# A change to a kernel

A Trainium2 kernel in raw Bass. Each change is traced through the code before it is run; then its result is given, and at the end why.

## The inputs

From the reference program:

~~~python
kernel_name = 'mk_flamingo_gated_d1_seqx_r2_81eb84'
~~~

The reference program's inputs, by name, type and shape:

~~~text
x: float32 [8, 512, 512]
ctx_1024: float32 [8, 512, 512]
g_xattn: float32 [1]
g_ffn: float32 [1]
L0_xattn_Wq_c: float32 [512, 512]
L0_xattn_bq_c: float32 [512]
L0_xattn_Wk_s: float32 [512, 512]
L0_xattn_bk_s: float32 [512]
L0_xattn_Wv_s: float32 [512, 512]
L0_xattn_bv_s: float32 [512]
L0_xattn_Wq_s: float32 [512, 512]
L0_xattn_bq_s: float32 [512]
L0_xattn_Wk_c: float32 [512, 512]
L0_xattn_bk_c: float32 [512]
L0_xattn_Wv_c: float32 [512, 512]
L0_xattn_bv_c: float32 [512]
L0_xattn_Wg: float32 [512, 1024]
L0_xattn_bg: float32 [512]
L0_ffn_router_w: float32 [512, 8]
L0_ffn_router_b: float32 [8]
L0_ffn_expert_w: float32 [8, 512, 512]
L0_ffn_expert_b: float32 [8, 512]
~~~

## The kernel

This version passes the check below. Parts that the changes do not touch are left out, as marked.

~~~python
from contextlib import ExitStack
import concourse.bass as bass
from concourse import mybir
from concourse.alu_op_type import AluOpType as ALU
F32 = mybir.dt.float32
F32R = mybir.dt.float32r
BF16 = mybir.dt.bfloat16
I32 = mybir.dt.int32
ACT = mybir.ActivationFunctionType
AX = mybir.AxisListType.X
P = 128
B, L, H, E = 8, 512, 512, 8
C = H // P
T = L // P
N = B * L
SCALE = float(H) ** -0.5
EPS = 1e-5
HI, LO = 0, 1
PASSES = ((HI, HI), (HI, LO), (LO, HI))
TILES = (N + E * (P - 1)) // P
SLOTS = E * N + TILES * P
TURN, BUFS = 6, 3
TURNS = -(-TILES // TURN)
EARLY_TURNS = ((B - 1) * L - E * (P - 1)) // P // TURN
EARLY = TURN * EARLY_TURNS
STAGED = 3
FILLS = 5
ROWX = H + 4
PARTS = 3
A_X, A_C, CT, XT, WV_S, WV_C, WG_C, WG_S = range(8)
# ... lines 31 to 33 left out
    def __init__(self, sync, scalar, vector, gpsimd, tensor):
        self.sync, self.scalar, self.vector, self.gpsimd, self.tensor = sync, scalar, vector, gpsimd, tensor
def f32(ap):
    return ap.bitcast(F32)
def gated_attention_and_experts(nc, x, ctx_in, g_xattn, g_ffn, Wq_c, bq_c, Wk_s, bk_s, Wv_s, bv_s,
# ... lines 39 to 43 left out
    x1_dram = nc.dram_tensor("x1_rows", (N + 1, ROWX), F32, kind="Internal").ap()
    x1_early = nc.dram_tensor("x1_rows_early", (N - L, ROWX), F32, kind="Internal").ap()
    list_dram = nc.dram_tensor("token_lists", (SLOTS, 1), I32, kind="Internal").ap()
    with ExitStack() as top:
        def sb(name, shape, dt=F32):
            return top.enter_context(nc.sbuf_tensor(name, shape, dt))
# ... lines 50 to 84 left out
        with nc.Block(no_gpsimd_drain=True) as block:
            @block.sync
            def _(sp):
                attention.sync(sp, weights.sync(sp), experts.sync(sp))
            @block.scalar
            def _(act):
                attention.scalar(act, weights.scalar(act), experts.scalar(act))
            @block.vector
            def _(dve):
                attention.vector(dve, weights.vector(dve), experts.vector(dve))
            @block.gpsimd
            def _(pool):
                attention.gpsimd(pool, weights.gpsimd(pool), experts.gpsimd(pool))
            @block.tensor
            def _(pe):
                attention.tensor(pe, weights.tensor(pe), experts.tensor(pe))
def product(pe, bank, lhsT, rhs, start=True, stop=True, before=lambda c: None):
    n = 0
    for c in range(C):
        before(c)
        for a, b in PASSES:
            last = pe.matmul(bank, lhsT(a, c), rhs(b, c), start=start and n == 0,
                             stop=stop and n == C * len(PASSES) - 1)
            n += 1
    return last
def await_count(engine, carrier, semaphore, count):
    engine.wait_ge(semaphore, count)
    engine.sem_inc(carrier, 1)
def opening_steps():
    def inputs(kinds, t):
        return [(kind, 0, 0, t) for kind in kinds]
    s = inputs(("XS",), 0) + [("SPLIT", 0)] + inputs(("XS",), 1) + inputs(("XN",), 0) + inputs(("XN",), 1)
    s += [("FOLD", 0), ("A", 0, 0)] + inputs(("XD", "XT"), 0) + [("A", 0, 1)] + inputs(("XD", "XT"), 1)
    s += inputs(("XS",), 2) + [("A", 0, 2)] + inputs(("XN",), 2) + inputs(("XS",), 3)
    s += [("A", 0, 3)] + inputs(("XN",), 3) + [("SPLIT", 1), ("FOLD", 1)] + inputs(("XD", "XT"), 2)
    s += inputs(("CD", "CT"), 0) + [("A", 1, 0)] + inputs(("XD", "XT"), 3) + [("A", 1, 1)]
    return s + inputs(("CD", "CT"), 1) + [("A", 1, 2), ("A", 1, 3)]
def weights_part(nc, scope, top, k, x1_dram, list_dram, w):
    arena, ident = k.arena, k.ident
    def sb(name, shape, dt=F32):
        return scope.enter_context(nc.sbuf_tensor(name, shape, dt))
    def sem(name):
        return top.enter_context(nc.semaphore(name))
# ... lines 128 to 141 left out
    fold = [scope.enter_context(nc.psum_tensor(f"w_fold{i}", [P, 512], F32)) for i in range(2)]
    for i in range(2):
        scope.enter_context(nc.psum_tensor(f"w_not_used{i}", [P, 512], F32))
    bank = [scope.enter_context(nc.psum_tensor(f"w_bank{i}", [P, 512], F32)) for i in range(4)]
# ... lines 146 to 153 left out
    SMALL = 16 * 7
    def sync(sp):
        def load(j):
            sp.dma_start(raw[:, j], matrices[j].rearrange("(c p) h -> p c h", p=P)).then_inc(raw_loaded[j], 16)
        def memory_free():
            sp.wait_ge(group_lo, 2 * C)
            sp.wait_ge(fold_read, 2)
        return load, memory_free
    def scalar(act):
        def load_small(to, of):
            act.dma_start(to, of, allow_slow_non_contiguous=True).then_inc(small_loaded, 16)
# ... lines 165 to 175 left out
        for part in list_dram.rearrange("(f p n) o -> f p (n o)", f=FILLS, p=P):
            act.dma_start(part, fill_i[:]).then_inc(drams_filled, 16)
        act.dma_start(x1_dram[N:N + 1, :].rearrange("o (p n) -> (o p) n", p=12), zeros[:]).then_inc(drams_filled, 16)
        def split(j):
            act.wait_ge(raw_loaded[j], 16)
            act.activation(nat[:, j % 2, HI], raw[:, j], ACT.Copy).then_inc(nat_hi, 1)
# ... lines 182 to 204 left out
        def then(ins):
            done[0] += 1
            ins.then_inc(pool_chain, 1)
            pool.wait_ge(pool_chain, done[0])
# ... lines 209 to 227 left out
        def run(step):
            if step == ("FOLD", 1):
                pool.wait_ge(drams_filled, 16 * (FILLS + 1))
        return run
    def vector(dve):
        def widen(d):
            dve.tensor_copy(bk_wide[:], b_col[:, 2 * d + 1].unsqueeze(2).to_broadcast([P, C, P])).then_inc(wide_made, 1)
        def split(j):
            dve.wait_ge(nat_hi, j + 1)
            dve.tensor_tensor(nat[:, j % 2, LO], raw[:, j], f32(nat[:, j % 2, HI]), ALU.subtract).then_inc(nat_lo, 1)
        def split_router():
            rest = router_sb
            for part in range(PARTS):
                dve.tensor_copy(k.router_parts[:, :, part], rest).then_inc(router_split, 1)
                dve.wait_ge(router_split, 2 * part + 1)
                if part < PARTS - 1:
                    dve.tensor_tensor(router_rest[:, part], rest, k.router_parts[:, :, part],
                                      ALU.subtract).then_inc(router_split, 1)
                    dve.wait_ge(router_split, 2 * part + 2)
                    rest = router_rest[:, part]
# ... lines 248 to 250 left out
        def run(step):
# ... lines 252 to 254 left out
            elif step[0] == "FOLD":
# ... lines 256 to 260 left out
                dve.tensor_copy(k.c_col[:, d], fold[0][:, 0:C])
                dve.tensor_scalar(k.u_const[:, d:d + 1], fold[0][:, C:C + 1], SCALE, None, ALU.mult)
                dve.tensor_copy(k.u_row[:, d], fold[1][:]).then_inc(fold_read, 1)
                dve.wait_ge(fold_read, d + 1)
# ... lines 265 to 276 left out
    def tensor(pe):
        pe.wait_ge(consts, 2)
        done = [0]
        def run(step):
            if step[0] == "FOLD":
                d = step[1]
                jq, jk = 2 * d, 2 * d + 1
                pe.wait_ge(wide_made, d + 1)
                pe.wait_ge(raw_loaded[jq], 16)
                if d:
                    pe.wait_ge(fold_read, d)
                for c in range(C):
                    pe.matmul(fold[1][:], bk_wide[:, c], raw[:, jq, c], start=c == 0, stop=c == C - 1)
                for c in range(C):
                    pe.matmul(fold[0][:, C:C + 1], bk_wide[:, c], b_col[:, 2 * d, c:c + 1], start=c == 0, stop=c == C - 1)
                pe.wait_ge(raw_loaded[jk], 16)
                for m in range(C):
                    for c in range(C):
                        last = pe.matmul(fold[0][:, m:m + 1], raw[:, jk, c, m * P:(m + 1) * P],
                                         b_col[:, 2 * d, c:c + 1], start=c == 0, stop=c == C - 1)
                last.then_inc(fold_mm, 1)
            elif step[0] == "A":
                _, d, m = step
                pe.wait_ge(nat_lo, 2 * d + 2)
                done[0] += 1
                if done[0] > 4:
                    pe.wait_ge(group_lo, done[0] - 4)
                product(pe, bank[(done[0] - 1) % 4][:], lambda a, c: nat[:, 0, a, c, m * P:(m + 1) * P],
                        lambda b, c: nat[:, 1, b, c]).then_inc(group_mm, 1)
                if done[0] == 2 * C:
                    pe.wait_ge(group_lo, 2 * C)
                    pe.wait_ge(fold_read, 2)
                    pe.wait_ge(router_split, 2 * PARTS - 1)
        return run
    return Part(sync, scalar, vector, gpsimd, tensor)
def steps_of_a_batch(first, last):
    def one(kind, rel, d, i):
        return [(kind, rel, d, i)]
    cur = lambda kind, d, i: one(kind, 0, d, i)
    prev = (lambda kind, i: one(kind, -1, 0, i)) if not first else (lambda kind, i: [])
    nxt = (lambda kind, i: one(kind, 1, 0, i)) if not last else (lambda kind, i: [])
    late = (lambda *ns: [("WT", 0, 0, n) for n in ns]) if first else (lambda *ns: [])
    load = (lambda *ks: [("EX", 0, 0, n) for n in ks]) if last else (lambda *ks: [])
    context = (lambda t: cur("CD", 0, t) + cur("CT", 0, t)) if first else (lambda t: [])
    s = cur("Q", 0, 0) + context(2) + cur("Q", 0, 1) + late(0) + context(3)
    s += cur("Q", 0, 2) + late(1) + prev("M", 0) + prev("M", 1) + prev("MX", 0) + prev("MX", 1) + prev("BS", 0)
    s += cur("Q", 0, 3) + late(2) + prev("BS", 1) + prev("M", 2) + prev("M", 3) + prev("NM", 0) + prev("NM", 1)
    s += cur("S", 0, 0) + late(3) + prev("MX", 2) + prev("BS", 2) + cur("S", 0, 1) + late(4)
    s += cur("S", 0, 2) + late(5) + prev("MX", 3) + prev("BS", 3) + cur("S", 0, 3) + cur("NP", 0, 3) + late(6)
    s += cur("V", 0, 0) + cur("PT", 0, 0) + cur("V", 0, 1) + prev("NT", 0) + load(0) + prev("NR", 0)
    s += cur("U", 0, 0) + cur("PT", 0, 1) + late(7, 8) + prev("LG", 0) + prev("LR", 0) + prev("NM", 2)
    s += cur("V", 0, 2) + prev("NT", 1) + late(9) + load(1) + prev("NR", 1)
    s += cur("U", 0, 1) + cur("PT", 0, 2) + late(10) + prev("LG", 1) + prev("LR", 1) + prev("NM", 3)
    s += cur("V", 0, 3) + prev("NT", 2) + load(2) + prev("NR", 2)
    s += cur("U", 0, 2) + cur("PT", 0, 3) + late(11) + prev("LG", 2) + prev("LR", 2)
    s += cur("U", 0, 3) + prev("NT", 3)
    table = (lambda i: one("TB", 0, 0, i)) if last else (lambda i: [])
    s += prev("NR", 3) + cur("Q", 1, 0) + late(12) + prev("LG", 3) + prev("LR", 3) + prev("RT", 0) + nxt("CD", 0)
    s += cur("Q", 1, 1) + late(13) + prev("RK", 0) + load(3) + nxt("CD", 1)
    s += cur("Q", 1, 2) + late(14) + load(4) + load(5) + nxt("XS", 0) + cur("Q", 1, 3) + late(15) + nxt("CT", 0) + load(6)
    s += nxt("XN", 0) + load(7) + cur("S", 1, 0) + nxt("CT", 1) + load(8)
    s += cur("S", 1, 1) + nxt("XD", 0) + load(9) + cur("S", 1, 2) + nxt("CD", 2) + load(10)
    s += cur("S", 1, 3) + cur("NP", 1, 3) + load(11) + nxt("CT", 2) + cur("V", 1, 0) + nxt("XT", 0) + cur("PT", 1, 0) + load(12)
    s += cur("V", 1, 1) + nxt("CD", 3) + nxt("CT", 3) + cur("PT", 1, 1) + load(13) + cur("U", 1, 0)
    s += prev("ID", 0) + nxt("XS", 1) + table(0)
    s += cur("V", 1, 2) + nxt("XN", 1) + cur("PT", 1, 2) + load(14) + cur("U", 1, 1) + nxt("XS", 2) + nxt("XD", 1) + table(1)
    s += cur("V", 1, 3) + nxt("XN", 2) + nxt("XT", 1) + cur("PT", 1, 3) + load(15) + cur("U", 1, 2) + load(16) + table(2)
    s += nxt("XS", 3) + nxt("XD", 2) + nxt("XT", 2) + nxt("XN", 3) + cur("U", 1, 3)
    s += load(17, 18) + cur("G", 0, 0) + nxt("XD", 3) + nxt("XT", 3) + load(19, 20)
    s += cur("G", 0, 1) + load(21, 22)
    return s + cur("G", 0, 2) + load(23) + cur("G", 0, 3)
IN_PLACES = {("C", 0): (0, 1), ("C", 2): (0, 2), ("X", 2): (0, 3),
             ("C", 1): (1, 1), ("C", 3): (1, 2), ("X", 3): (1, 3),
             ("X", 0): (2, 1), ("X", 1): (2, 2)}
IN_PLACES_FIRST = {("X", 1): (0, 1), ("C", 0): (0, 2), ("C", 2): (0, 3),
                   ("X", 2): (1, 1), ("C", 1): (1, 2), ("C", 3): (1, 3),
                   ("X", 0): (2, 1), ("X", 3): (2, 2)}
IN_LOADS = (3, 3, 2)
def steps_after():
    names = """GA0 GA1 M0 M1 EX24 EX25 EX26 EX27 EX28 MX0 BS0 GA2 EX29 EX30 EX31 TP0 NM0 GA3 MX1 BS1 GA4 GA5 M2 T0 M3
               NM1 T1 MX2 BS2 T2 NT0 MX3 BS3 NR0 T3 LG0 NT1 LR0 NM2 NR1 T4 LG1 NT2 LR1 NM3 NR2 T5 LG2 NT3 LR2 NR3 T6 LG3 LR3 T7 RT0
               T8
               IW0 RK0 T9 TB3 T10 TB4 T11 TB5 T12 TB6"""
    names = names.split() + [f"T{n}" for n in range(13, EARLY)]
    return [(name.rstrip("0123456789"), 0, 0, int(name.lstrip("ABCDEFGHIJKLMNOPQRSTUVWXYZ"))) for name in names]
EXPERTS_STEPS = ("TB", "GA", "IW", "TP", "T", "REST")
EXPERT_ORDER = (A_X, WV_S, A_C, CT, XT, WV_C, WG_C, WG_S)
def attention_part(nc, scope, top, k, x_rows, c_rows, x1_dram, x1_early, list_dram, expert_w,
# ... lines 365 to 372 left out
    def sb(name, shape, dt=F32):
        return scope.enter_context(nc.sbuf_tensor(name, shape, dt))
    def ps(name):
        return scope.enter_context(nc.psum_tensor(name, [P, 512], F32))
    def sem(name):
        return top.enter_context(nc.semaphore(name))
# ... lines 379 to 403 left out
    slot_i = sb("slot_i", [P, T], I32)
    def part_of_rows(i, part):
        if part < 2:
            return normed_t[:, part]
        return (normed, diff)[i % 2][:, 0:H // 2].bitcast(BF16).rearrange("p (c t) -> p c t", c=C)
    mm_bank = [ps("mm0"), ps("mm1")]
    tr_bank = [ps("tr0"), ps("tr1")]
    u_bank = [ps(f"u{i}") for i in range(C)]
    q_mm, v_mm, s_mm, u_mm, g_mm = sem("q_mm"), sem("v_mm"), sem("s_mm"), sem("u_mm"), sem("g_mm")
# ... lines 413 to 436 left out
    def per_dir(b, d, i):
        return 8 * b + 4 * d + i + 1
    def per_batch(b, i):
        return 4 * b + i + 1
    def per_slot(b, t):
        return 2 * b + t // 2 + 1
    def tile(i):
        return slice(i * P, (i + 1) * P)
    def place_of(kind, b, t):
        places = IN_PLACES_FIRST if isinstance(b, int) and b == 0 else IN_PLACES
        return places[kind, t][0]
    def loads_of(kind, b, t):
        places = IN_PLACES_FIRST if isinstance(b, int) and b == 0 else IN_PLACES
        buf, nth = places[kind, t]
        return 16 * (IN_LOADS[buf] * b + nth)
    def keys_of(d):
        return CT if d == 0 else XT
    def queries_of(d):
        return XT if d == 0 else CT
    def expert_chunk(n):
        return EXPERT_ORDER[n // C], n % C, n % 3 if n < E * C - 5 else 3 + n - (E * C - 5)
    def wait_place(engine, e):
        if e in (A_X, A_C, CT):
            engine.wait_ge(q_mm, per_dir(B - 1, 0 if e == A_X else 1, C - 1))
        elif e in (WV_S, WV_C, XT):
            engine.wait_ge(v_mm, per_dir(B - 1, 0 if e == WV_S else 1, T - 1))
        else:
            engine.wait_ge(g_mm, 4 * B)
    IN_MM = ("Q", "V", "S", "G")
    IN_TR = ("PT", "CT", "XT", "M", "NT", "RK", "WT")
    class Banks:
        def __init__(self):
            self.n = {"mm": 0, "tr": 0}
            self.of_rows, self.of_mixture = {}, {}
        def take(self, step):
            kind, rel, d, i = step
            if kind in ("NR", "LR"):
                return self.of_rows[i]
            if kind == "MX":
                return self.of_mixture[i]
            if kind not in IN_MM + IN_TR:
                return None
            ring, banks = ("mm", mm_bank) if kind in IN_MM else ("tr", tr_bank)
            self.n[ring] += 2 if kind == "RK" else 1
            bank = banks[(self.n[ring] - 1) % 2]
            if kind == "NT":
                self.of_rows[i] = bank
            elif kind == "M":
                self.of_mixture[i] = bank
            return bank
    def wait_readers(pe, b, step):
        kind, rel, d, i = step
        if kind == "Q":
            pe.wait_ge(q_lo, per_dir(b + rel, d, i))
        elif kind == "V":
            pe.wait_ge(v_lo, per_dir(b + rel, d, i))
        elif kind == "S":
            pe.wait_ge(exp_done, per_dir(b + rel, d, i))
        elif kind == "PT":
            pe.wait_ge(pt_lo, per_dir(b + rel, d, i))
        elif kind == "G":
            pe.wait_ge(tanh_done, per_batch(b + rel, i))
        elif kind == "CT":
            pe.wait_ge(ct_lo, per_batch(b + rel, i))
        elif kind == "XT":
            pe.wait_ge(xt_lo, per_batch(b + rel, i))
        elif kind == "M":
            pe.wait_ge(x1_done, per_batch(b + rel, i))
        elif kind == "NT":
            pe.wait_ge(lg_read, per_batch(b + rel, i))
        elif kind == "RK":
            pe.wait_ge(ranks_read, b + rel + 1)
        elif kind == "WT":
            pe.wait_ge(wt_lo, i + 1)
    def sync(sp, weights_run, experts_run):
        def rows(b, t):
            return bass.ds(b * L + t * P, P)
        def after_x(b, t):
            await_count(sp, waits_passed_sp, xt_tr, per_batch(b, t))
            await_count(sp, waits_passed_sp, x_dotted, per_batch(b, t))
        def after_c(b, t):
            await_count(sp, waits_passed_sp, ct_tr, per_batch(b, t))
            await_count(sp, waits_passed_sp, c_dotted, per_batch(b, t))
        def load_x(b, t):
            buf = place_of("X", b, t)
            sp.dma_start(in_tile[:, buf], x_rows[rows(b, t), :]).then_inc(in_loaded[buf], 16)
        def load_c(b, t):
            buf = place_of("C", b, t)
            sp.dma_start(in_tile[:, buf], c_rows[rows(b, t), :]).then_inc(in_loaded[buf], 16)
        def load_residual(b, t, first=False, last_of_all=False):
            if not first:
                await_count(sp, waits_passed_sp, x1_stored[t % 2], 16 * (per_slot(b, t) - 1))
                if not last_of_all:
                    await_count(sp, waits_passed_sp, x1_copied[t % 2], 16 * (per_slot(b, t) - 1))
                await_count(sp, waits_passed_sp, normed_ready, per_batch(b, t) - 2)
            sp.dma_start(x1_tile[:, t % 2], x_rows[rows(b, t), :]).then_inc(res_loaded[t % 2], 16)
        def store_x1(b, t, last=False):
            sp.wait_ge(x1_done, per_batch(b, t))
            sp.dma_start(x1_dram[rows(b, t), 0:H], x1_tile[:, t % 2]).then_inc(x1_stored[t % 2], 16)
            if not last:
                sp.dma_start(x1_early[rows(b, t), 0:H], x1_tile[:, t % 2]).then_inc(x1_copied[t % 2], 16)
        def store_stats(b, last=False):
            def to(dram):
                return dram[bass.ds(b * L, L), H:ROWX].rearrange("(t p) s -> p t s", p=P)
            sp.wait_ge(gate_ready, b + 1)
            sp.wait_ge(normed_ready, 4 * b + 4)
            sp.dma_start(to(x1_dram), stats[:]).then_inc(stats_stored, 16)
            if not last:
                sp.dma_start(to(x1_early), stats[:]).then_inc(stats_copied, 16)
        def end_batch(b):
            store_x1(b, 0)
            store_x1(b, 1)
            load_residual(b, 2)
            load_residual(b, 3)
            store_x1(b, 2)
            store_x1(b, 3)
        def load_expert(n):
            e, c, place = expert_chunk(n)
            if place >= 5:
                sp.wait_ge(mix_done, T * B)
            elif place >= 3:
                sp.wait_ge(lg_mm, 4 * B - 4)
            elif n >= 3:
                sp.wait_ge(ex_lo, n - 2)
            sp.dma_start(stage[place], expert_w[e, tile(c), :]).then_inc(ex_loaded[place], 16)
        def load_next(b, first=False):
            if first:
                after_c(b - 1, 2)
            else:
                after_x(b - 1, 2)
            load_c(b, 0)
            if first:
                after_c(b - 1, 3)
            else:
                after_x(b - 1, 3)
            load_c(b, 1)
            after_x(b - 1, 3 if first else 1)
            load_x(b, 0)
        def load_rest(b):
            after_c(b, 0)
            load_c(b, 2)
            after_c(b, 1)
            load_c(b, 3)
            after_x(b, 0)
            load_x(b, 1)
            after_c(b, 2)
            load_x(b, 2)
            after_c(b, 3)
            load_x(b, 3)
        load_weight, weights_done = weights_run
        sp.sem_inc(stats_stored, 16)
        sp.sem_inc(stats_copied, 16)
        load_x(0, 0)
        load_weight(0)
        load_weight(1)
        load_x(0, 1)
# ... lines 593 to 603 left out
        weights_done()
        for n in range(4 * C):
            if n == 2:
                after_c(0, 1)
                load_c(0, 3)
                load_next(1, first=True)
            if n >= 2:
                sp.wait_ge(wt_tr, n - 1)
            sp.dma_start(x1_tile[:, n % 2], late_weights[n // C][tile(n % C), :]).then_inc(wt_loaded[n % 2], 16)
        sp.wait_ge(wt_tr, 4 * C)
        load_residual(0, 0, first=True)
        load_residual(0, 1, first=True)
        load_rest(1)
        with sp.Fori(1, B - 1) as b:
            load_next(b + 1)
            end_batch(b - 1)
            store_stats(b - 1)
            load_residual(b, 0)
            load_residual(b, 1)
            load_rest(b + 1)
        after_x(B - 1, 3)
        after_c(B - 1, 3)
        for n in range(3):
            load_expert(n)
        end_batch(B - 2)
        for n in range(3, 5):
            load_expert(n)
        store_stats(B - 2)
        load_residual(B - 1, 0)
        load_residual(B - 1, 1)
        for n in range(5, 17):
            load_expert(n)
        for n in range(17, 17 + EARLY // 2):
            load_expert(n)
            experts_run("IX", n - 17)
        for n in range(17 + EARLY // 2, E * C):
            load_expert(n)
        store_x1(B - 1, 0, last=True)
        experts_run("BIAS", 0)
        experts_run("BIAS", 1)
        store_x1(B - 1, 1, last=True)
        load_residual(B - 1, 2, last_of_all=True)
        load_residual(B - 1, 3, last_of_all=True)
        store_x1(B - 1, 2, last=True)
        store_x1(B - 1, 3, last=True)
        store_stats(B - 1, last=True)
        experts_run("REST", 0)
    def tensor(pe, weights_run, experts_run):
        held = {"mm": [], "tr": []}
        def take(b, step, before_loop):
            ring, banks = ("mm", mm_bank) if step[0] in IN_MM else ("tr", tr_bank)
            groups = held[ring]
            groups.append((before_loop, step))
            if len(groups) > 2:
                ago, prev = groups[-3]
                wait_readers(pe, b - (before_loop - ago), prev)
            return banks[(len(groups) - 1) % 2]
        of_rows = {}
        turn = [0]
        def transposes(bank, block_of):
            for n in range(4):
                last = pe.transpose(bank[:, tile(n)], block_of(n), ident[:])
            return last
        def run(b, steps):
            here = turn[0]
            for step in steps:
                kind, rel, d, i = step
                bb = b + rel
                if kind in IN_MM + IN_TR:
                    bank = take(b, step, here)
                if kind == "RK":
                    bank = take(b, step, here)
                elif kind == "NT":
                    of_rows[i] = bank
                if kind == "Q":
                    if i == 0 and d == 0:
                        pe.wait_ge(xt_lo, 4 * b + 4)
                    product(pe, bank[:], lambda a, c: arena[:, A_X + d, a, c, tile(i)],
                            lambda p, c: arena[:, queries_of(d), p, c]).then_inc(q_mm, 1)
                elif kind == "V":
                    if here == 0 and i == 0:
                        pe.wait_ge(wt_lo, C * (d + 1))
                    product(pe, bank[:], lambda a, c: arena[:, keys_of(d), a, c, tile(i)],
                            lambda p, c: arena[:, WV_S + d, p, c]).then_inc(v_mm, 1)
                elif kind == "S":
                    if d == 0 and i == 0:
                        pe.wait_ge(ct_lo, 4 * b + 4)
                    product(pe, bank[:], lambda a, c: q_pair[:, a, c, tile(i)],
                            lambda p, c: arena[:, keys_of(d), p, c],
                            before=lambda c: pe.wait_ge(q_lo, per_dir(b, d, c)) if i == 0 else None
                            ).then_inc(s_mm, 1)
                elif kind == "PT":
                    if i == 0:
                        pe.wait_ge(probs_ready, per_dir(b, d, 3))
                    transposes(bank, lambda n: probs[:, n, tile(i)]).then_inc(pt_tr, 1)
                elif kind == "U":
                    if i == 0 and not (here == 0 and d == 0):
                        pe.wait_ge(u_lo, 8 * b + 4 * d)
                    pe.wait_ge(pt_lo, per_dir(b, d, i))
                    pe.wait_ge(v_lo, per_dir(b, d, i))
                    for m in range(C):
                        for n, (a, p) in enumerate(PASSES):
                            last = pe.matmul(u_bank[m][:], v_pair[:, i % 2, a, tile(m)], pt_pair[:, i % 2, p],
                                             start=i == 0 and n == 0, stop=i == T - 1 and n == 2)
                        if i == T - 1:
                            last.then_inc(u_mm, 1)
                elif kind == "G":
                    def attended_is_there(d):
                        return lambda c: pe.wait_ge(u_lo, per_dir(b, d, c)) if i == 0 else None
                    if here == 0 and i == 0:
                        pe.wait_ge(wt_lo, 4 * C)
                    product(pe, bank[:], lambda a, c: arena[:, WG_C, a, c, tile(i)],
                            lambda p, c: c2s_pair[:, p, c], stop=False, before=attended_is_there(0))
                    product(pe, bank[:], lambda a, c: arena[:, WG_S, a, c, tile(i)],
                            lambda p, c: q_pair[:, p, c], start=False,
                            before=attended_is_there(1)).then_inc(g_mm, 1)
                elif kind == "WT":
                    pe.wait_ge(wt_loaded[i % 2], 16 * (i // 2 + 1))
                    transposes(bank, lambda n: x1_tile[:, i % 2, tile(n)]).then_inc(wt_tr, 1)
                elif kind == "CT":
                    buf = place_of("C", bb, i)
                    pe.wait_ge(in_loaded[buf], loads_of("C", bb, i))
                    transposes(bank, lambda n: in_tile[:, buf, tile(n)]).then_inc(ct_tr, 1)
                elif kind == "XT":
                    pe.wait_ge(x_normed, per_batch(bb, i))
                    buf = place_of("X", bb, i)
                    transposes(bank, lambda n: in_tile[:, buf, tile(n)]).then_inc(xt_tr, 1)
                elif kind == "M":
                    if i == 0:
                        pe.wait_ge(mix_done, 4 * bb + 4)
                    transposes(bank, lambda n: probs[:, n, tile(i)]).then_inc(m_tr, 1)
                elif kind == "NT":
                    pe.wait_ge(normed_ready, per_batch(bb, i))
                    transposes(bank, lambda n: (normed, diff)[i % 2][:, tile(n)]).then_inc(nt_tr, 1)
                elif kind == "LG":
                    pe.wait_ge(nt_third, per_batch(bb, i))
                    for c in range(C):
                        for part in range(PARTS):
                            n = PARTS - part
                            last = pe.matmul(of_rows[i][:, 0:n * E], part_of_rows(i, part)[:, c],
                                             router_parts[:, c, 0:n].rearrange("p n e -> p (n e)"),
                                             start=c == 0 and part == 0, stop=c == C - 1 and part == PARTS - 1)
                    last.then_inc(lg_mm, 1)
                elif kind == "RK":
                    pe.wait_ge(one_hot_ready, bb + 1)
                    for t in range(T):
                        for s in range(t + 1):
                            pe.matmul(bank[:, t * E:(t + 1) * E],
                                      (before_bf if s == t else ones_bf)[:], one_hot[:, s],
                                      start=s == 0, stop=s == t)
                    for s in range(T):
                        last = pe.matmul(bank[:, T * E:(T + 1) * E], ones_bf[:], one_hot[:, s],
                                         start=s == 0, stop=s == T - 1)
                    last.then_inc(rk_mm, 1)
        for step in opening_steps():
            if step[0] in ("SPLIT", "FOLD", "A"):
# ... lines 760 to 768 left out
        for step in steps_after():
# ... lines 770 to 774 left out
    def scalar(act, weights_run, experts_run):
        banks = Banks()
        in_tail = [False]
        def run(b, steps, first=False):
            for kind, rel, d, i in steps:
                bb = b + rel
                bank = banks.take((kind, rel, d, i))
                if kind == "Q":
                    if d == 0 and not first:
                        act.wait_ge(mix_done, per_batch(b - 1, i))
                    act.wait_ge(q_mm, per_dir(b, d, i))
# ... lines 786 to 790 left out
                elif kind == "S":
                    if d == 0 and i == 0 and not first:
                        act.wait_ge(m_tr, 4 * b)
                    act.wait_ge(neg_top_ready, per_dir(b, d, i))
                    act.activation(probs[:, i], bank[:], ACT.Exp, bias=neg_top[:, d, i:i + 1], scale=SCALE,
                                   accum_out=p_sum[:, d, i:i + 1]).then_inc(exp_done, 1)
                elif kind == "PT":
                    act.wait_ge(pt_tr, per_dir(b, d, i))
                    act.activation(pt_pair[:, i % 2, HI], bank[:], ACT.Copy).then_inc(pt_hi, 1)
                elif kind == "U" and i == T - 1:
                    to = c2s_pair if d == 0 else q_pair
                    for m in range(C):
# ... lines 803 to 850 left out
        for step in opening_steps():
# ... lines 852 to 860 left out
        for step in steps_after():
# ... lines 862 to 866 left out
    def vector(dve, weights_run, experts_run):
        banks = Banks()
        chain = {"base": 0, "n": 0}
        def then(ins):
            chain["n"] += 1
            ins.then_inc(dve_chain, 1)
            dve.wait_ge(dve_chain, chain["base"] + chain["n"])
        def bn_ready(ins):
            then(ins)
            dve.sem_inc(waits_passed_dve, 1)
        def normalise_rows(b, d, i):
            dve.wait_ge(exp_done, per_dir(b, d, i))
            then(dve.reciprocal(p_inv[:, d, i:i + 1], p_sum[:, d, i:i + 1]))
            dve.tensor_scalar(probs[:, i], probs[:, i], p_inv[:, d, i:i + 1], None,
                              ALU.mult).then_inc(probs_ready, 1)
        def low(to, bank, hi, bias=None):
            if bias is None:
                return dve.tensor_tensor(to, bank, f32(hi), ALU.subtract)
            return dve.scalar_tensor_tensor(to, bank, bias, f32(hi), ALU.add, ALU.subtract)
        def run(b, steps):
            for kind, rel, d, i in steps:
# ... lines 888 to 971 left out
                elif kind == "NT":
                    rows = bank[:].rearrange("p (c t) -> p c t", c=C)
                    dve.wait_ge(nt_first, per_batch(bb, i))
                    dve.tensor_tensor(rows, rows, part_of_rows(i, 0), ALU.subtract).then_inc(nt_rest, 1)
                elif kind == "NR":
                    dve.wait_ge(nt_second, per_batch(bb, i))
                    dve.tensor_tensor(part_of_rows(i, 2), bank[:].rearrange("p (c t) -> p c t", c=C),
                                      part_of_rows(i, 1), ALU.subtract).then_inc(nt_third, 1)
                elif kind == "LR":
                    dve.wait_ge(lg_mm, per_batch(bb, i))
# ... lines 982 to 1017 left out
        for step in opening_steps():
# ... lines 1019 to 1031 left out
        for step in steps_after():
# ... lines 1033 to 1037 left out
    def gpsimd(pool, weights_run, experts_run):
        chain = {"base": 0, "n": 0}
        def then(ins):
            chain["n"] += 1
            ins.then_inc(pool_chain, 1)
            await_count(pool, waits_passed, pool_chain, chain["base"] + chain["n"])
        def deviation(stat):
            mean, var, rstd = stat[:, 0:1], stat[:, 1:2], stat[:, 2:3]
            then(pool.tensor_scalar(rstd, var, EPS, None, ALU.add))
            then(pool.tensor_tensor(rstd, rstd, minus_half[:], ALU.pow))
            return pool.tensor_scalar(var, mean, rstd, -1.0, ALU.mult, ALU.mult)
        def run(b, steps):
            for kind, rel, d, i in steps:
# ... lines 1051 to 1066 left out
                elif kind == "RK":
                    await_count(pool, waits_passed, slots_ready, bb + 1)
                    await_count(pool, waits_passed, ids_ready, bb + 1)
                    for t in range(T):
                        pool.indirect_dma_start(
                            out=list_dram, out_offset=bass.IndirectOffsetOnAxis(ap=slot_i[:, t:t + 1], axis=0),
                            in_=token_ids[:, t:t + 1], in_offset=None).then_inc(listed, 16)
                elif kind == "ID":
                    await_count(pool, waits_passed, listed, 16 * T * (bb + 1))
                    pool.tensor_scalar(token_ids[:], token_ids[:], float(L), None, ALU.add).then_inc(ids_ready, 1)
        pool.sem_inc(ids_ready, 1)
        for step in opening_steps():
# ... lines 1079 to 1091 left out
        for step in steps_after():
# ... lines 1093 to 1097 left out
    part = Part(sync, scalar, vector, gpsimd, tensor)
    part.mix_done, part.m_tr, part.listed, part.ex_lo = mix_done, m_tr, listed, ex_lo
    stage += [normed[:], normed_t[:].rearrange("p n c t -> p (n c t)").bitcast(F32)]
    part.stage = stage
    part.x1_stored, part.stats_stored = x1_stored, stats_stored
    part.x1_copied, part.stats_copied = x1_copied, stats_copied
    return part
DVE_LINKS = 46
POOL_LINKS = 24
def over_the_late_tiles(engine, step):
    with engine.Fori(EARLY_TURNS, TURNS - 2) as turn:
        for r in range(TURN):
            step(turn, r, None)
    for n in range(TURN * (TURNS - 2), TILES):
        step(n // TURN, n % TURN, n)
def ahead(turn, r, tile, k):
    if tile is not None and tile + k >= TILES:
        return None
    return turn + (r + k) // TURN, (r + k) % TURN, None if tile is None else tile + k
def experts_part(nc, scope, top, k, x1_dram, x1_early, list_dram, out_rows, expert_b, attention):
    arena, ident, list_start, list_end, tile_no = k.arena, k.ident, k.list_start, k.list_end, k.tile_no
    def sb(name, shape, dt=F32):
        return scope.enter_context(nc.sbuf_tensor(name, shape, dt))
    def sem(name):
        return top.enter_context(nc.semaphore(name))
    place = [0]
    def in_u(n, dt=F32):
        flat = k.u_row[:].rearrange("p d h -> p (d h)")[:, place[0]:place[0] + n]
        place[0] += n
        return flat.bitcast(dt) if dt != F32 else flat
# ... lines 1128 to 1142 left out
    banks = [scope.enter_context(nc.psum_tensor(f"e_bank{i}", [P, 512], F32)) for i in range(8)]
    tr_bank, y_bank = banks[0:2] + banks[4:5], banks[5:8]
# ... lines 1145 to 1155 left out
    def nth(turn, r):
        return TURN * turn + r
    def sync(sp):
        def start_of(n):
            return sp.value_load(start_i[0:1, bass.ds(n, 1)], min_val=0, max_val=SLOTS - P)
        def load_in(turn, r, tile):
            if tile is None or tile >= EARLY + TURN:
                sp.wait_ge(row_loaded[r], 16 * turn)
            sp.dma_start(idx_in[:, r:r + 1], list_dram[bass.ds(start_of(nth(turn, r)), P), :]
                         ).then_inc(idx_in_loaded[r], 16)
        def load_out(turn, r, tile):
            sp.wait_ge(row_stored[r], 16 * turn)
            sp.dma_start(idx_out[:, r:r + 1], list_dram[bass.ds(start_of(nth(turn, r)), P), :]
                         ).then_inc(idx_out_loaded[r], 16)
        def step(turn, r, tile):
            if later := ahead(turn, r, tile, TURN):
                load_in(*later)
            load_out(turn, r, tile)
# ... lines 1174 to 1198 left out
    def gpsimd(pool):
# ... lines 1200 to 1228 left out
        def run(kind, i):
# ... lines 1230 to 1241 left out
            elif kind == "REST":
                over_the_late_tiles(pool, step)
                for r in range(TURN):
                    await_count(pool, waits_passed, row_stored[r], 16 * len(range(r, TILES, TURN)))
        return run
    def scalar(act):
        def normalise(turn, r, tile):
            act.wait_ge(row_loaded[r], 16 * (turn + 1))
            if tile is None or tile >= BUFS:
                act.wait_ge(e_tr, nth(turn, r) - BUFS + 1)
            act.activation(normed[:, r % BUFS], row[:, r, 0:H], ACT.Identity, bias=row[:, r, H + 1:H + 2],
                           scale=row[:, r, H + 2:H + 3]).then_inc(e_normed, 1)
        def high(turn, r, tile):
            act.wait_ge(e_tr, nth(turn, r) + 1)
            act.activation(n_pair[:, r % BUFS, HI], tr_bank[r % BUFS][:].rearrange("p (c t) -> p c t", c=C),
                           ACT.Copy).then_inc(e_hi, 1)
        def step(turn, r, tile):
            if later := ahead(turn, r, tile, 1):
                high(*later)
            if later := ahead(turn, r, tile, 2):
                normalise(*later)
        def run(kind, i):
            if kind == "TP":
                normalise(0, 0, 0)
                high(0, 0, 0)
                normalise(0, 1, 1)
            elif kind == "T":
                step(i // TURN, i % TURN, i)
            elif kind == "REST":
                over_the_late_tiles(act, step)
# ... lines 1272 to 1274 left out
        def then(ins):
            links[0] += 1
            ins.then_inc(chain_s, 1)
            dve.wait_ge(chain_s, links[0])
        def count_tiles(offset):
            then(dve.tensor_tensor(count, list_end[:], list_start[:], ALU.subtract))
            then(dve.tensor_scalar(count, count, 1.0 / P, offset - 0.5 + 0.5 / P, ALU.mult, ALU.add))
            then(dve.tensor_copy(count_i, count))
            then(dve.tensor_copy(count, count_i))
        def sum_up():
            of, to = count, 0
            for d in (1, 2, 4):
                dve.tensor_copy(sums[:, to, 0:d], of[:, 0:d])
                then(dve.tensor_tensor(sums[:, to, d:E], of[:, d:E], of[:, 0:E - d], ALU.add))
                of, to = sums[:, to], 1 - to
            return of
        def look_up(n, ends, weights):
            e_of, t_of, over = e_of_tile[:, 0:n], t_of_tile[:, 0:n], passed[:, 0:n]
            numbers = tile_no[:, 0:n]
            then(dve.tensor_tensor(over, numbers.unsqueeze(2).to_broadcast([P, n, E]),
                                   ends.unsqueeze(1).to_broadcast([P, n, E]), ALU.is_ge))
            then(dve.reduce_sum(e_of, over, axis=AX))
            then(dve.tensor_tensor(over, over, weights.unsqueeze(1).to_broadcast([P, n, E]), ALU.mult))
            then(dve.reduce_sum(t_of, over, axis=AX))
        def starts_of(first, n):
            e_of, t_of, numbers = e_of_tile[:, 0:n], t_of_tile[:, 0:n], tile_no[:, 0:n]
            then(dve.tensor_tensor(t_of, numbers, t_of, ALU.subtract))
            if first:
                then(dve.tensor_scalar(t_of, t_of, taken[:, 0:1], None, ALU.add))
            then(dve.tensor_scalar(t_of, t_of, float(P), None, ALU.mult))
            then(dve.scalar_tensor_tensor(t_of, e_of, float(N), t_of, ALU.mult, ALU.add))
            dve.tensor_copy(start_i[:, first:first + n], t_of).then_inc(starts_ready, 1)
            then(dve.tensor_scalar(e_of, e_of, E - 1.0, None, ALU.min))
            dve.tensor_copy(expert_i[:, first:first + n], e_of).then_inc(experts_ready, 1)
# ... lines 1309 to 1333 left out
        def low(turn, r, tile):
            dve.wait_ge(e_hi, nth(turn, r) + 1)
            dve.tensor_tensor(n_pair[:, r % BUFS, LO], tr_bank[r % BUFS][:].rearrange("p (c t) -> p c t", c=C),
                              f32(n_pair[:, r % BUFS, HI]), ALU.subtract).then_inc(e_lo, 1)
# ... lines 1338 to 1354 left out
        def step(turn, r, tile):
            if later := ahead(turn, r, tile, 1):
                low(*later)
            finish(turn, r, tile)
        def run(kind, i):
            if kind == "TB":
                make_table(i)
            elif kind == "TP":
                low(0, 0, 0)
            elif kind == "T":
                step(i // TURN, i % TURN, i)
            elif kind == "REST":
                over_the_late_tiles(dve, step)
        return run
    def tensor(pe):
        def transpose_rows(turn, r, tile):
            pe.wait_ge(e_normed, nth(turn, r) + 1)
            if tile is None or tile >= BUFS:
                pe.wait_ge(e_lo, nth(turn, r) - BUFS + 1)
            for c in range(C):
                last = pe.transpose(tr_bank[r % BUFS][:, c * P:(c + 1) * P],
                                    normed[:, r % BUFS, c * P:(c + 1) * P], ident[:])
            last.then_inc(e_tr, 1)
        def step(turn, r, tile):
            e = pe.value_load(expert_i[0:1, bass.ds(nth(turn, r), 1)], min_val=0, max_val=E - 1)
            if later := ahead(turn, r, tile, 1):
                transpose_rows(*later)
            pe.wait_ge(e_lo, nth(turn, r) + 1)
            if tile is None or tile >= BUFS:
                pe.wait_ge(e_bias, nth(turn, r) - BUFS + 1)
            product(pe, y_bank[r % BUFS][:], lambda a, c: n_pair[:, r % BUFS, a, c],
                    lambda b, c: arena[:, bass.ds(e, 1), b, c].rearrange("p o d -> p (o d)")).then_inc(e_mm, 1)
        def run(kind, i):
            if kind == "TP":
                pe.wait_ge(experts_ready, 1)
                transpose_rows(0, 0, 0)
                pe.wait_ge(attention.ex_lo, E * C)
            elif kind == "T":
                step(i // TURN, i % TURN, i)
            elif kind == "REST":
                pe.wait_ge(experts_ready, 2)
                over_the_late_tiles(pe, step)
        return run
    part = Part(sync, scalar, vector, gpsimd, tensor)
    part.stage = [bias[:, i] for i in range(STAGED)]
    return part
_INS = ["x", "ctx_1024", "g_xattn", "g_ffn", "L0_xattn_Wq_c", "L0_xattn_bq_c", "L0_xattn_Wk_s", "L0_xattn_bk_s",
# ... lines 1402 to 1404 left out
def kernel(**inputs):
# ... lines 1406 to 1411 left out
    for name in _INS:
        a = _np.ascontiguousarray(inputs[name])
        arrays[f"in_{name}"] = a
        args.append(nc.dram_tensor(f"in_{name}", a.shape, _mybir.dt.from_np(a.dtype), kind="ExternalInput").ap())
    args.append(nc.dram_tensor("out", (B, L, H), _mybir.dt.float32, kind="ExternalOutput").ap())
# ... lines 1417 to 1420 left out
~~~

## The check

Each version is built for the chip and then run in the instruction-level simulator with its race detector on. The run must end, and the outputs must be finite and agree with the reference within bounds. A version can fail by a data race, a semaphore race, a deadlock, NaN or inf, wrong values, a read of memory that it has not written, or a refusal by the build. The simulator fills memory that was never written with NaN and refuses most reads of bytes that still belong to an earlier tile.

## Change 1, to the kernel above

~~~diff
--- before.py
+++ after.py
@@ -323,17 +323,15 @@
     s += cur("Q", 0, 3) + late(2) + prev("BS", 1) + prev("M", 2) + prev("M", 3) + prev("NM", 0) + prev("NM", 1)
     s += cur("S", 0, 0) + late(3) + prev("MX", 2) + prev("BS", 2) + cur("S", 0, 1) + late(4)
     s += cur("S", 0, 2) + late(5) + prev("MX", 3) + prev("BS", 3) + cur("S", 0, 3) + cur("NP", 0, 3) + late(6)
-    s += cur("V", 0, 0) + cur("PT", 0, 0) + cur("V", 0, 1) + prev("NT", 0) + load(0) + prev("NR", 0)
-    s += cur("U", 0, 0) + cur("PT", 0, 1) + late(7, 8) + prev("LG", 0) + prev("LR", 0) + prev("NM", 2)
-    s += cur("V", 0, 2) + prev("NT", 1) + late(9) + load(1) + prev("NR", 1)
-    s += cur("U", 0, 1) + cur("PT", 0, 2) + late(10) + prev("LG", 1) + prev("LR", 1) + prev("NM", 3)
-    s += cur("V", 0, 3) + prev("NT", 2) + load(2) + prev("NR", 2)
-    s += cur("U", 0, 2) + cur("PT", 0, 3) + late(11) + prev("LG", 2) + prev("LR", 2)
-    s += cur("U", 0, 3) + prev("NT", 3)
+    s += prev("NT", 0) + cur("V", 0, 0) + cur("PT", 0, 0) + prev("NR", 0) + cur("V", 0, 1) + load(0)
+    s += prev("LG", 0) + cur("U", 0, 0) + prev("LR", 0) + prev("NM", 2) + cur("PT", 0, 1) + late(7) + prev("NT", 1)
+    s += prev("NR", 1) + cur("V", 0, 2) + late(8) + cur("PT", 0, 2) + late(9) + load(1) + cur("U", 0, 1) + prev("LG", 1)
+    s += prev("LR", 1) + prev("NM", 3) + late(10) + cur("V", 0, 3) + cur("PT", 0, 3) + load(2) + prev("NT", 2)
+    s += cur("U", 0, 2) + prev("NR", 2) + late(11) + cur("U", 0, 3) + prev("LG", 2) + prev("LR", 2)
     table = (lambda i: one("TB", 0, 0, i)) if last else (lambda i: [])
-    s += prev("NR", 3) + cur("Q", 1, 0) + late(12) + prev("LG", 3) + prev("LR", 3) + prev("RT", 0) + nxt("CD", 0)
-    s += cur("Q", 1, 1) + late(13) + prev("RK", 0) + load(3) + nxt("CD", 1)
-    s += cur("Q", 1, 2) + late(14) + load(4) + load(5) + nxt("XS", 0) + cur("Q", 1, 3) + late(15) + nxt("CT", 0) + load(6)
+    s += cur("Q", 1, 0) + prev("NT", 3) + late(12) + prev("NR", 3) + nxt("CD", 0)
+    s += cur("Q", 1, 1) + prev("LG", 3) + late(13) + prev("LR", 3) + prev("RT", 0) + load(3) + nxt("CD", 1) + nxt("XS", 0)
+    s += cur("Q", 1, 2) + late(14) + prev("RK", 0) + load(4) + cur("Q", 1, 3) + load(5) + late(15) + nxt("CT", 0) + load(6)
     s += nxt("XN", 0) + load(7) + cur("S", 1, 0) + nxt("CT", 1) + load(8)
     s += cur("S", 1, 1) + nxt("XD", 0) + load(9) + cur("S", 1, 2) + nxt("CD", 2) + load(10)
     s += cur("S", 1, 3) + cur("NP", 1, 3) + load(11) + nxt("CT", 2) + cur("V", 1, 0) + nxt("XT", 0) + cur("PT", 1, 0) + load(12)
@@ -462,28 +460,28 @@
             engine.wait_ge(v_mm, per_dir(B - 1, 0 if e == WV_S else 1, T - 1))
         else:
             engine.wait_ge(g_mm, 4 * B)
+    def tr_bank_of(step):
+        kind, rel, d, i = step
+        if kind in ("M", "WT") or kind == "NT" and rel == 0:
+            return tr_bank[i % 2]
+        return tr_bank[0 if kind in ("PT", "RK") else 1]
     IN_MM = ("Q", "V", "S", "G")
     IN_TR = ("PT", "CT", "XT", "M", "NT", "RK", "WT")
     class Banks:
         def __init__(self):
-            self.n = {"mm": 0, "tr": 0}
-            self.of_rows, self.of_mixture = {}, {}
+            self.n = 0
         def take(self, step):
             kind, rel, d, i = step
             if kind in ("NR", "LR"):
-                return self.of_rows[i]
+                return tr_bank_of(("NT", rel, d, i))
             if kind == "MX":
-                return self.of_mixture[i]
-            if kind not in IN_MM + IN_TR:
+                return tr_bank_of(("M", rel, d, i))
+            if kind in IN_TR:
+                return tr_bank_of(step)
+            if kind not in IN_MM:
                 return None
-            ring, banks = ("mm", mm_bank) if kind in IN_MM else ("tr", tr_bank)
-            self.n[ring] += 2 if kind == "RK" else 1
-            bank = banks[(self.n[ring] - 1) % 2]
-            if kind == "NT":
-                self.of_rows[i] = bank
-            elif kind == "M":
-                self.of_mixture[i] = bank
-            return bank
+            self.n += 1
+            return mm_bank[(self.n - 1) % 2]
     def wait_readers(pe, b, step):
         kind, rel, d, i = step
         if kind == "Q":
@@ -572,11 +570,12 @@
             load_c(b, 1)
             after_x(b - 1, 3 if first else 1)
             load_x(b, 0)
-        def load_rest(b):
+        def load_rest_of_c(b):
             after_c(b, 0)
             load_c(b, 2)
             after_c(b, 1)
             load_c(b, 3)
+        def load_rest_of_x(b):
             after_x(b, 0)
             load_x(b, 1)
             after_c(b, 2)
@@ -613,25 +612,27 @@
         sp.wait_ge(wt_tr, 4 * C)
         load_residual(0, 0, first=True)
         load_residual(0, 1, first=True)
-        load_rest(1)
+        load_rest_of_c(1)
+        load_rest_of_x(1)
         with sp.Fori(1, B - 1) as b:
             load_next(b + 1)
             end_batch(b - 1)
+            load_residual(b, 0)
+            load_rest_of_c(b + 1)
             store_stats(b - 1)
-            load_residual(b, 0)
             load_residual(b, 1)
-            load_rest(b + 1)
+            load_rest_of_x(b + 1)
         after_x(B - 1, 3)
         after_c(B - 1, 3)
         for n in range(3):
             load_expert(n)
         end_batch(B - 2)
-        for n in range(3, 5):
+        load_residual(B - 1, 0)
+        for n in range(3, 9):
             load_expert(n)
         store_stats(B - 2)
-        load_residual(B - 1, 0)
         load_residual(B - 1, 1)
-        for n in range(5, 17):
+        for n in range(9, 17):
             load_expert(n)
         for n in range(17, 17 + EARLY // 2):
             load_expert(n)
@@ -649,16 +650,21 @@
         store_stats(B - 1, last=True)
         experts_run("REST", 0)
     def tensor(pe, weights_run, experts_run):
-        held = {"mm": [], "tr": []}
+        held = {"mm0": None, "mm1": None, "tr0": None, "tr1": None}
+        products = [0]
         def take(b, step, before_loop):
-            ring, banks = ("mm", mm_bank) if step[0] in IN_MM else ("tr", tr_bank)
-            groups = held[ring]
-            groups.append((before_loop, step))
-            if len(groups) > 2:
-                ago, prev = groups[-3]
+            if step[0] in IN_TR:
+                bank = tr_bank_of(step)
+                name = "tr0" if bank is tr_bank[0] else "tr1"
+            else:
+                name = f"mm{products[0] % 2}"
+                bank = mm_bank[products[0] % 2]
+                products[0] += 1
+            if held[name]:
+                ago, prev = held[name]
                 wait_readers(pe, b - (before_loop - ago), prev)
-            return banks[(len(groups) - 1) % 2]
-        of_rows = {}
+            held[name] = before_loop, step
+            return bank
         turn = [0]
         def transposes(bank, block_of):
             for n in range(4):
@@ -671,10 +677,6 @@
                 bb = b + rel
                 if kind in IN_MM + IN_TR:
                     bank = take(b, step, here)
-                if kind == "RK":
-                    bank = take(b, step, here)
-                elif kind == "NT":
-                    of_rows[i] = bank
                 if kind == "Q":
                     if i == 0 and d == 0:
                         pe.wait_ge(xt_lo, 4 * b + 4)
@@ -736,11 +738,12 @@
                     pe.wait_ge(normed_ready, per_batch(bb, i))
                     transposes(bank, lambda n: (normed, diff)[i % 2][:, tile(n)]).then_inc(nt_tr, 1)
                 elif kind == "LG":
+                    bank = tr_bank_of(("NT", rel, d, i))
                     pe.wait_ge(nt_third, per_batch(bb, i))
                     for c in range(C):
                         for part in range(PARTS):
                             n = PARTS - part
-                            last = pe.matmul(of_rows[i][:, 0:n * E], part_of_rows(i, part)[:, c],
+                            last = pe.matmul(bank[:, 0:n * E], part_of_rows(i, part)[:, c],
                                              router_parts[:, c, 0:n].rearrange("p n e -> p (n e)"),
                                              start=c == 0 and part == 0, stop=c == C - 1 and part == PARTS - 1)
                     last.then_inc(lg_mm, 1)
~~~

### Trace

1. The diff, hunk by hunk.
 - `steps_of_a_batch`: NT/NR/LG/LR/NM/RT/RK of the previous batch are re-interleaved with V, PT, U and Q; WT ("late"), EX ("load"), CD and XS shift a little.
 - `tr_bank_of`, `Banks`: tr banks become a fixed function of the step instead of a ring; the mm ring stays.
 - `load_rest` splits into a C part and an X part.
 - `sync`: `load_residual(b, 0)` and the C loads come before `store_stats(b - 1)`; in the tail, experts 3 to 8 come before it.
 - PE `take`: one held entry per bank, and RK takes one bank instead of two.
 - LG: uses `tr_bank_of(("NT", ...))`.

2. Do all engines agree on banks? PE, ACT and DVE use the same `tr_bank_of`; NR and LR ask for NT with their own `rel`, MX asks for M, and LG asks for NT. In batches NT has rel -1, so tr1; after the last batch rel is 0, so `i % 2`. The mm count per batch is Q 8 + V 8 + S 8 + G 4 = 28, which is even, so parity repeats. Agreement holds.

3. Is NT's row still in its bank when LG, LR and NR come? In a middle batch tr1 carries: M1, M3, NT0, NR0, LG0, LR0, NT1, NR1, LG1, LR1, NT2, NR2, LG2, LR2, NT3, NR3, LG3, LR3, CT0, CT1, CT2, XT0, CT3, XT1, XT2, XT3. No tr1 transpose lies between an NT and its LR. NT1 on PE waits by `pe.wait_ge(lg_read, ...)` for row 0, and LR0 precedes NT1 in DVE order. CT0 waits for LR3 likewise. NT0 waits `x1_done` of M3, and MX3 stands earlier.

4. tr0 in a middle batch: M0, M2, PT(0,0..3), RK, PT(1,0..3). PT(0,0) waits `x1_done` for M2 (MX2 earlier). RK waits `pt_lo` of PT(0,3). PT(1,0) waits `ranks_read`, which follows RK. RK needs only `(T+1)*E` = 40 columns, so losing the second take loses no space. Its old wait on the other bank protected nothing it writes.

5. First batch: WT i takes `i % 2`. tr1 sees CT2, CT3, WT1, WT3, ... WT15, CT0 of the next; tr0 sees WT0, 2, 4, 6, PT0, PT1, WT8, PT2, WT10, PT3, WT12, WT14, PT(1,*). Each take after a bank's first waits `wt_lo`, `pt_lo` or `ct_lo` for a step already listed. Late numbers run 0 to 15 once each. V's wait `wt_lo >= 4` has late(3) before it. In `opening_steps` all XT and CT go through tr1; weights own `w_fold`, `w_not_used`, `w_bank`, and the two unused ones stand in the third and fourth positions, where attention creates tr0 and tr1. No overlap there.

6. Loop entry: does the held entry match the entry at the end of a loop trip? Every batch with a successor ends tr0 with PT(1,3) and tr1 with XT3; mm ends with G2 and G3. The wait index `b - (before_loop - ago)` therefore means the same on trip 1 as on trip 5. After the loop, the last batch has no nxt, so tr1 ends with NT3 rel -1; M1 in the tail then waits lg_read at `per_batch(b + rel, 3)`, the previous batch's row. The turn bookkeeping between runs is left out.

7. Tail: M0 tr0, M1 tr1, M2 tr0 (MX0 earlier), M3 tr1 (MX1 earlier), NT0 tr0 (MX2 earlier), NT1 tr1 (MX3 earlier), NT2 tr0 (LR0 earlier), NT3 tr1 (LR1 earlier), RK tr0 (LR2 earlier). NT1 comes before LR0 there, but in the other bank. The experts use `banks[0:2] + banks[4:5]` and `banks[5:8]`, so positions 2 and 3 remain free for tr0 and tr1.

8. Are PT and V pairs overwritten too early? Direction 0 on PE is now: V0, PT0, V1, LG0, U0, PT1, NT1, V2, PT2, U1, LG1, V3, PT3, NT2, U2, U3. PT2's evacuation writes `pt_pair[:, 0]`, read by U0; U0 precedes PT2. PT3 writes slot 1, read by U1; U1 precedes PT3. V2 follows U0 and V3 follows U1. ACT waits on `pt_tr`; the Trainium skill states that matmuls complete in program order, so pt_tr after PT2 covers U0. Closed.

9. Is `normed_t` (parts 0 and 1) overwritten before LG reads it? ACT's writes start after `nt_tr` of the next row, and each LG(i) precedes NT(i+1) on PE, tail included. The same in-order completion closes this. NM2 rewrites `normed`, holding row 0's third part; NM2 follows LR0 in the step list, and the wait that must hold it behind LG0 is in lines left out. NM3 follows LR1. Other engines' NM lines are left out.

10. CD0 now precedes LG3 and LR3, and XS0 precedes RK. Could their scratch be `diff`, which holds row 3's third part until LG3? Their bodies are left out; nothing printed gives CD that buffer. This remains a residual risk.

11. SP order, middle trip. `load_residual(b, 0)` waits `x1_stored[0]` and `x1_copied[0]` for stores just issued by `end_batch(b - 1)`, and normed_ready 4b - 1, i.e. NM2. `load_rest_of_c` waits for CT0, CD0, CT1 and CD1 of the next batch. Does CT1 need `store_stats(b - 1)` or residual (b,1)? CT1 follows S(1,0); the printed waits on its path include q_lo, ct_lo and lg_read, and none is on stats. `store_stats` then waits gate_ready b and normed_ready 4b, produced by RK and NM3 earlier. Residual (b,1) waits normed_ready 4b; it is first consumed by MX1 in the next trip. The X loads follow CT2, XT0 and CT3, whose inputs are already issued: X1 after XT0, X2 after CT2, X3 after CT3. No cycle.

12. In-tile places are unchanged: place 0 in order C0, C2, X2, place 1 C1, C3, X3, place 2 X0, X1. The split keeps that order, so `loads_of` counts still match. XS0's earlier slot needs X0, loaded in `load_next(b + 1)`, at the head of the trip.

13. Tail of SP: experts 3 to 8 before `store_stats(B - 2)`. `load_expert(8)` waits ex_lo 6, which needs EX0 to EX5. Those precede late steps of the last batch: EX0-3 use A_X, whose `wait_place` is Q(0,*), and EX4, EX5 use WV_S, waiting V(0,3). None waits on the delayed stats store or on residual (B-1,1). n = 8 is only loaded, to stage 2, after EX5 freed it. `gate_ready` and NM3 come before EX4. Loads 0 to 23 each appear once in the steps.

14. Is `stats` rewritten before the later store has read it? The next writers are in the next trip, and the `stats_stored`/`stats_copied` priming shows that they are counted; the waits themselves are left out. SP issues that store without needing anything from the next trip, so such a wait can be met.

15. Weighing: the riskiest new access is NT(i+1) onto tr1, the bank LR(i) reads, closed by `pe.wait_ge(lg_read, per_batch(b + rel, i))`. SP reordering shows no cycle. Only the unseen scratch of CD and XS leaves doubt. The forecast is a pass.

Verdict before the run: it passes the check (chance of passing: 85 in 100).

### Result

The version passed the check.

## Why change 1 passed

A near version deadlocked:

~~~text
DeadlockException: Deadlock detected!
simulate(): machine quiescent with 9 timeline(s) still parked — deadlock:
  Core 0: ACT waits for PE, PE waits for DVE, DVE waits for ACT.
  The program has branches, so an instruction said to be still to come may never run.
  Core 0: ACT is stuck at I-1837 (Activation, kernel.py:839): nt_tr (Sem129) is 28 and must be >= 29. PE I-7971 (Matmult, kernel.py:671) would add 1, but comes 4 instructions after I-7967, where PE is stuck; 3 more instructions would add to it.
[cut]
~~~

From that version to this one:

~~~diff
--- before.py
+++ after.py
@@ -463,5 +463,5 @@
     def tr_bank_of(step):
         kind, rel, d, i = step
-        if kind in ("M", "WT"):
+        if kind in ("M", "WT") or kind == "NT" and rel == 0:
             return tr_bank[i % 2]
         return tr_bank[0 if kind in ("PT", "RK") else 1]
~~~

The version could most easily break in the tail. `steps_after` lists `MX2 BS2 T2 NT0 MX3` and later `NT1 LR0`: a transpose comes before the drain of an earlier group.

The added `kind == "NT" and rel == 0` keeps this right. NT0 takes tr0, last held by M2, and waits `x1_done` 31 from MX2, already listed. NT1 takes tr1, last held by M3, and MX3 precedes it; NT1 does not need LR0, since row 0 sits in tr0.

In the near version every NT took tr1. NT0 then met M3 and PE waited for `x1_done` 4·7+3+1 = 32, from MX3. MX3 stands behind NT0 in the step list. Vector's NT0 waits `nt_first`, and ACT waits for `nt_tr` 29 = 4·7+0+1, NT0's own transposes. That matches ACT to PE to DVE to ACT, and 29 with three more increments to come names NT0. Likely PE's stuck wait is this one; the message cuts it off.

Had NT0 passed, NT1 before LR0 would likely have closed a second circle (not run). Inside batches MX3 precedes NT0 and each LR precedes the next NT, so tr1 alone serves there. The rule comes from the code: a bank's previous reader must precede the step that retakes it in the engines' lists, where the reader's engine also waits in that step.

On a chip. No chip run of this version is shown, and a pass in the simulator leaves that open.

The trace in hindsight. The forecast was right. Step 7 decided it: "NT2 tr0 (LR0 earlier)" and its neighbours check each tail retake against the list order, including "NT0 tr0 (MX2 earlier)" and NT1 coming before LR0 in the other bank. Step 15 ranked a `lg_read` wait as the closing line; the tail bank choice of step 7 is what the near version shows to be deciding. Steps 10 and 14 rested on left-out lines (scratch of CD and XS, the waits on `stats_stored`); step 11's producer of `gate_ready` and step 13's claim that no step waits on the stats store did too. The pass settles these doubts for the simulator only.

To carry over. When a rotating bank choice becomes fixed per step kind, walk every step list, the tail separately, and check that the reader of a bank's previous group stands before the step that retakes the bank.
